# A change to a kernel

A Trainium2 kernel in Tile for eight cores. Each change is traced through the code before it is run; then its result is given, and at the end why.

## The inputs

From the reference program:

~~~python
kernel_name = 'mk_conv_preact_d2_conv_nchw8_71512b'
_drawn_inputs = setup_float32
def setup_float32(seed: int = 0):
    np.random.seed(seed)
    _w = jnp.asarray
    def _rec_inputs():
        import jax
        import jax.numpy as jnp
        _gk = jax.random.key(0)
        x = -9.629e-05 + 1 * jax.random.normal(jax.random.fold_in(_gk, 1), (8, 8, 1024, 1024), jnp.float32)
        return x
    x = _rec_inputs()
    def _L0_conv_setup():
        import jax, jax.numpy as jnp
        import numpy as np
        import math
        B, C_IN, C_OUT = (32, 8, 8)
        H, W = (1024, 1024)
        KH, KW = (3, 3)
        STRIDE = 1
        PAD = 1
        key = jax.random.key(0)
        k1, k2, k3 = jax.random.split(key, 3)
        stdv = math.sqrt(1.0 / (C_IN * KH * KW))
        x = jax.random.normal(k1, (B, C_IN, H, W), dtype=jnp.float32)
        weight = jax.random.uniform(k2, (C_OUT, C_IN, KH, KW), dtype=jnp.float32, minval=-stdv, maxval=stdv)
        bias = jax.random.uniform(k3, (C_OUT,), dtype=jnp.float32, minval=-stdv, maxval=stdv)
        return {'input': x, 'weight': weight, 'bias': bias}
    _L0_conv_all = _L0_conv_setup()
    _L0_conv_in = {k: v for k, v in _L0_conv_all.items() if k in ('weight', 'bias', )}
    del _L0_conv_all
    def _L1_conv_setup():
        import jax, jax.numpy as jnp
        import numpy as np
        key = jax.random.key(0)
        k1, k2, k3 = jax.random.split(key, 3)
        x = jax.random.normal(k1, (16, 8, 1024, 1024), dtype=jnp.float32)
        weight = jax.random.normal(k2, (8, 8, 3, 3), dtype=jnp.float32) * 0.1
        bias = jax.random.normal(k3, (8,), dtype=jnp.float32) * 0.1
        return {'x': x, 'weight': weight, 'bias': bias}
    _L1_conv_all = _L1_conv_setup()
    _L1_conv_in = {k: v for k, v in _L1_conv_all.items() if k in ('weight', 'bias', )}
    del _L1_conv_all
    return {
        "x": x,
        "L0_conv_weight": _L0_conv_in["weight"],
        "L0_conv_bias": _L0_conv_in["bias"],
        "L1_conv_weight": _L1_conv_in["weight"],
        "L1_conv_bias": _L1_conv_in["bias"],
    }
def setup_float32(seed=0):
    import zlib
    import numpy as np
    out = dict(_drawn_inputs(seed))
    spreads = {}
    factors = {}
    for name, (base, spread) in spreads.items():
        noise = np.random.default_rng([zlib.crc32(name.encode()), seed]).standard_normal(out[name].shape)
        drawn = base * np.exp(spread * noise) if base else spread * noise
        out[name] = jnp.asarray(drawn.astype(out[name].dtype))
    for name, factor in factors.items():
        out[name] = (out[name] * factor).astype(out[name].dtype)
    return out
def setup_inputs():
    return {k: jnp.asarray(v).astype(jnp.bfloat16) for k, v in setup_float32(0).items()}
~~~

## The kernel

This version passes the check below.

~~~python
import numpy as np
import concourse.bass as bass
from concourse import mybir
from concourse.expressions import smax, smin
from concourse.libnrt import PhysicalAddress, get_dma_mask_from_physical, logical_to_physical_core_id
BF = mybir.dt.bfloat16
F32 = mybir.dt.float32
A = mybir.ActivationFunctionType
ALU = mybir.AluOpType
ET = mybir.EngineType
AX = mybir.AxisListType
NIMG = 8
NW = 7
NB = 13
ROWS = 146
C = 1024
CP = 1026
RING = 6
NORM = float(2 * 1024 * 1024)
ORDER = list(range(1, 12)) + [0, 12]
B12 = 136
PHYS = [[logical_to_physical_core_id(lg, nid, trn_type="TRN2") for lg in range(128)] for nid in range(2)]
def input_shard_spec():
    return {}
def _tables():
    p = np.arange(128)
    row, ch = p // 8, p % 8
    grp = ch // 2
    onehot = (grp[:, None] == np.arange(4)[None, :]).astype(np.float32)
    core = np.zeros((8, 128, 24), np.float32)
    for pid in range(8):
        w = pid - 1
        m = np.ones((128, 4), np.float32)
        if w == 0:
            m[row < 2, 0] = 0
            m[row < 1, 2] = 0
        if w == NW - 1:
            m[row >= 14, 1] = 0
            m[row == 13, 3] = 0
        core[pid, :, 0:4] = m
        core[pid, :, 4:8] = 1 - m
        if w >= 0:
            hi = 12 if w == NW - 1 else 10
            def own(idx, lo, up):
                j = row - idx
                return ((j >= lo) & (j < up)).astype(np.float32)[:, None] * onehot
            core[pid, :, 8:12] = own(2, 0, 12) * (12 * 1024 / NORM)
            core[pid, :, 12:16] = own(2, 8, hi) * (1024 / NORM)
            core[pid, :, 16:20] = own(1, 0, 12) / NORM
            core[pid, :, 20:24] = own(1, 8, hi) / NORM
    mask = np.zeros((128, 3, 14), np.float32)
    ident = np.zeros((128, 3, 112), np.float32)
    for kh in range(3):
        for o in range(14):
            mask[row - o == kh, kh, o] = 1
    for o in range(14):
        for c in range(8):
            ident[(row == o + 1) & (ch == c), 1, o * 8 + c] = 1
    shared = np.concatenate([mask.reshape(128, -1), ident.reshape(128, -1)], 1)
    sel = np.zeros((1, 4, 128), np.float32)
    for g in range(4):
        sel[0, g, grp == g] = 1
    rep = np.zeros((8, 128), np.float32)
    rep[ch, p] = 1
    return core, shared, sel, rep
def kernel(tc, ins, outs):
    nc = tc.nc
    x, out = ins["x"], outs[0]
    core_np, shared_np, sel_np, rep_np = _tables()
    d_core = nc.inline_tensor(core_np, name="d_core")
    d_shared = nc.inline_tensor(shared_np.astype(np.dtype(mybir.dt.np(BF))), name="d_shared")
    d_sel = nc.inline_tensor(sel_np, name="d_sel")
    d_rep = nc.inline_tensor(rep_np.astype(np.dtype(mybir.dt.np(BF))), name="d_rep")
    GROUPS = [list(range(8))]
    pid = nc.sync.partition_id()
    base = nc.sync.snap(smax(pid - 1, 0) * ROWS)
    from contextlib import ExitStack
    with ExitStack() as es:
        pool = es.enter_context(tc.sbuf_pool(name="big", bufs=1))
        small = es.enter_context(tc.sbuf_pool(name="small", bufs=2))
        psum = es.enter_context(tc.psum_pool(name="psum", bufs=3))
        psmall = es.enter_context(tc.psum_pool(name="psmall", bufs=2))
        es.enter_context(tc.manual_schedule(engines={ET.Pool, ET.SP}))
        X = [pool.tile([128, NB, CP], BF, name=f"x{q}") for q in range(2)]
        Y = [pool.tile([112, NB, CP], BF, name=f"y{q}") for q in range(2)]
        L = [pool.tile([96, NW, CP], BF, name=f"land{q}") for q in range(RING)]
        core = pool.tile([128, 24], F32, name="core")
        shared = pool.tile([128, 42 + 336], BF, name="shared")
        sel = pool.tile([1, 4, 128], F32, name="sel")
        rep = pool.tile([8, 128], BF, name="rep")
        wc = [pool.tile([8, 73], BF, name=f"wc{q}") for q in range(2)]
        T = [pool.tile([128, 3, 112], BF, name="T0"), pool.tile([128, 3, 96], BF, name="T1")]
        bvec = [pool.tile([128, 1], F32, name=f"bv{q}") for q in range(2)]
        eps = pool.tile([128, 1], F32, name="eps")
        junk = pool.tile([128, C], BF, name="junk")
        recv = [pool.tile([1, 8, 8], F32, name=f"recv{q}") for q in range(2)]
        dummy = pool.tile([128, 1], F32, name="dummy")
        nc.vector.memset(eps[:], 1e-5)
        nc.scalar.activation(dummy[:], eps[:], A.Sqrt)
        def load(i):
            xt = X[i % 2]
            xv = x[i].rearrange("c r w -> r c w")
            def go():
                for b in ORDER:
                    if b == 0:
                        nc.sync.dma_start(out=xt[16:128, 0, 1:1025], in_=xv[bass.ds(base, 14)])
                        nc.sync.dma_start(out=xt[0:16, 0, 1:1025], in_=xv[bass.ds(smax(base - 2, 0), 2)])
                    elif b == 12:
                        nc.sync.dma_start(out=xt[0:112, 12, 1:1025], in_=xv[bass.ds(base + (B12 - 2), 14)])
                        nc.sync.dma_start(out=xt[112:128, 12, 1:1025], in_=xv[bass.ds(smin(base + (B12 + 12), 1022), 2)])
                    else:
                        nc.sync.dma_start(out=xt[:, b, 1:1025], in_=xv[bass.ds(base + (12 * b - 2), 16)])
            if i < 2:
                go()
            else:
                with tc.If(pid > 0):
                    go()
        nc.scalar.dma_start(out=core[:], in_=d_core[bass.ds(nc.scalar.partition_id(), 1)].rearrange("a p f -> (a p) f"))
        nc.scalar.dma_start(out=shared[:], in_=d_shared[:])
        nc.scalar.dma_start(out=rep[:], in_=d_rep[:])
        for q, nm in enumerate(("L0", "L1")):
            with nc.allow_non_contiguous_dma(reason="tiny weights"):
                nc.scalar.dma_start(out=wc[q][:, 0:72].rearrange("i (k o) -> i k o", o=8), in_=ins[f"{nm}_conv_weight"][:].rearrange("o i kh kw -> i (kh kw) o"))
                nc.scalar.dma_start(out=wc[q][:, 72:73], in_=ins[f"{nm}_conv_bias"][:].unsqueeze(1))
        nc.scalar.dma_start(out=sel[:], in_=d_sel[:])
        load(0)
        load(1)
        masks = shared[:, 0:42].rearrange("p (k o) -> p k o", k=3)
        ident = shared[:, 42:378].rearrange("p (k m) -> p k m", k=3)
        for q in range(2):
            r = psmall.tile([128, 128], F32, name="r", tag="ps")
            no = 14 if q == 0 else 12
            nc.tensor.matmul(r[:, 0:73], lhsT=rep[:], rhs=wc[q][:], start=True, stop=True)
            nc.vector.tensor_copy(bvec[q][:], r[:, 72:73])
            t = T[q][:].rearrange("p k (o c) -> p k o c", c=8)
            tmp = small.tile([128, 3, no * 8], BF, name="tmp", tag="tmp", bufs=1)
            tv = tmp[:].rearrange("p k (o c) -> p k o c", c=8)
            for kh in range(3):
                mb = masks[:, kh, 0:no].unsqueeze(1).unsqueeze(3).to_broadcast([128, 3, no, 8])
                rb = r[:, kh * 24:kh * 24 + 24].rearrange("p (k c) -> p k c", k=3).unsqueeze(2).to_broadcast([128, 3, no, 8])
                for kw in range(3):
                    nc.vector.tensor_tensor((t if kh == 0 else tv)[:, kw], mb[:, kw], rb[:, kw], ALU.mult)
                if kh:
                    nc.vector.tensor_tensor(T[q][:], T[q][:], tmp[:], ALU.add)
        def stats_x(i):
            xt = X[i % 2]
            bn = small.tile([128, NB, 2, 6], F32, name="bn", tag="bn", bufs=1)
            for b in ORDER:
                for h in range(2):
                    nc.vector.bn_stats(bn[:, b, h, :], xt[:, b, 1 + 512 * h:513 + 512 * h])
            ag = small.tile([128, 2, 2], F32, name="ag", tag="ag")
            nc.vector.bn_aggr(ag[:, 0, :], bn[:, 0:12].rearrange("p a b s -> p (a b s)"))
            nc.vector.bn_aggr(ag[:, 1, :], bn[:, 12].rearrange("p b s -> p (b s)"))
            sq = small.tile([128, 2], F32, name="sq", tag="sq")
            nc.vector.tensor_tensor(sq[:], ag[:, :, 0], ag[:, :, 0], ALU.mult)
            nc.vector.tensor_tensor(ag[:, :, 1], ag[:, :, 1], sq[:], ALU.add)
            return ag
        nx = [0]
        def exchange(ag, k, q):
            g0 = 8 if q == 0 else 16
            pr = psmall.tile([128, 128], F32, name="pr", tag="ps")
            for s in range(2):
                nc.tensor.matmul(pr[0:1, 4 * s:4 * s + 4], lhsT=ag[0:k, 0, s:s + 1], rhs=core[0:k, g0:g0 + 4], start=True, stop=False)
                nc.tensor.matmul(pr[0:1, 4 * s:4 * s + 4], lhsT=ag[0:k, 1, s:s + 1], rhs=core[0:k, g0 + 4:g0 + 8], start=False, stop=True)
            mine = small.tile([1, 8], F32, name="mine", tag="mine")
            nc.vector.tensor_copy(mine[:], pr[0:1, 0:8])
            rv = recv[nx[0] % 2]
            nx[0] += 1
            with tc.collective(replica_groups=GROUPS, shared_outs=[rv[:]], sems=1, stream="st") as cc:
                inc = cc.remote_dma_broadcast_einops(rv[:], mine[:], remote_sem=cc.sems[0], repeat="R p f -> S p R f")
                cc.wait_inc(cc.sems[0], inc, acquire=[rv[:]])
            return rv
        def prep(rv, q, dst):
            kk, mm = (128, 112) if q == 0 else (112, 96)
            pb = psmall.tile([128, 128], F32, name="pb", tag="ps")
            rvv = rv[:].rearrange("p r (s g) -> p r s g", s=2)
            for g in range(4):
                nc.tensor.matmul(pb[:, 0:16], lhsT=sel[0:1, g, :], rhs=rvv[:, :, :, g], start=g == 0, stop=g == 3)
            st = small.tile([128, 8], F32, name="st", tag="st")
            nc.vector.tensor_reduce(out=st[:, 0:2], in_=pb[:, 0:16].rearrange("p (r s) -> p s r", s=2), axis=AX.X, op=ALU.add)
            nc.vector.scalar_tensor_tensor(out=st[:, 2:3], in0=st[:, 0:1], scalar=st[:, 0:1], in1=st[:, 1:2], op0=ALU.mult, op1=ALU.subtract)
            nc.vector.tensor_scalar(st[:, 2:3], st[:, 2:3], -1.0, 0.0, ALU.mult, ALU.max)
            nc.scalar.activation(st[:, 3:4], st[:, 2:3], A.Sqrt, bias=eps[:])
            hl = small.tile([128, 2], BF, name="hl", tag="hl")
            nc.vector.tensor_copy(hl[:, 0:1], st[:, 0:1])
            nc.vector.tensor_copy(dst[0:kk, :, 0:CP:CP - 1], hl[0:kk, 0:1].unsqueeze(2).to_broadcast([kk, NB, 2]))
            nc.vector.tensor_tensor(hl[:, 1:2], st[:, 0:1], hl[:, 0:1], ALU.subtract)
            nc.vector.reciprocal(st[:, 4:5], st[:, 3:4])
            w = small.tile([128, 3, 112], BF, name="w", tag="w")
            nc.vector.scalar_tensor_tensor(out=w[0:kk, :, 0:mm], in0=T[q][0:kk], scalar=st[0:kk, 4:5], in1=ident[0:kk, :, 0:mm], op0=ALU.mult, op1=ALU.add)
            nc.vector.tensor_tensor(st[:, 5:6], bvec[q][:], st[:, 0:1], ALU.add)
            nc.vector.tensor_scalar(st[:, 6:8], core[:, 4 + 2 * q:6 + 2 * q], hl[:, 0:1], None, ALU.mult)
            for j in range(6):
                kw, s = j // 2, j % 2
                nc.tensor.matmul(pb[0:mm, 32:33], lhsT=w[0:kk, kw, 0:mm], rhs=hl[0:kk, s:s + 1], start=j == 0, stop=j == 5)
            c = small.tile([112, 1], F32, name="c", tag="c")
            nc.vector.tensor_tensor(c[0:mm], st[0:mm, 5:6], pb[0:mm, 32:33], ALU.subtract)
            lo, up = (0, 16) if q == 0 else (0, 8)
            nc.vector.tensor_scalar(dst[lo:up, 0, :], dst[lo:up, 0, :], core[lo:up, 2 * q:2 * q + 1], st[lo:up, 6:7], ALU.mult, ALU.add)
            nc.vector.tensor_scalar(dst[96:kk, 12, :], dst[96:kk, 12, :], core[96:kk, 2 * q + 1:2 * q + 2], st[96:kk, 7:8], ALU.mult, ALU.add)
            return w, c
        def conv(w, b, src, q):
            kk, mm = (128, 112) if q == 0 else (112, 96)
            ps = psum.tile([128, C], F32, name="ps", tag="conv")
            for kw in range(3):
                for h in range(2):
                    nc.tensor.matmul(ps[0:mm, h * 512:h * 512 + 512], lhsT=w[0:kk, kw, 0:mm], rhs=src[0:kk, b, h * 512 + kw:h * 512 + kw + 512], start=kw == 0, stop=kw == 2)
            return ps
        def conv0(i, w, c):
            acc = small.tile([112, 2, NB], F32, name="acc", tag="acc")
            for b in ORDER:
                ps = conv(w, b, X[i % 2], 0)
                yb = Y[i % 2][:, b, 1:1025]
                nc.scalar.activation(yb, ps[0:112], A.Identity, bias=c[:], accum_out=acc[:, 0, b:b + 1])
                nc.vector.scalar_tensor_tensor(out=junk[0:112], in0=yb, scalar=1.0, in1=yb, op0=ALU.mult, op1=ALU.mult, accum_out=acc[:, 1, b:b + 1])
            ag = small.tile([112, 2, 2], F32, name="agy", tag="agy")
            nc.vector.tensor_reduce(out=ag[:, 0, :], in_=acc[:, :, 0:12], axis=AX.X, op=ALU.add)
            nc.vector.tensor_copy(ag[:, 1, :], acc[:, :, 12])
            return ag
        def conv1(i, w, c):
            for b in ORDER:
                ps = conv(w, b, Y[i % 2], 1)
                nc.scalar.activation(Y[i % 2][0:96, b, 1:1025], ps[0:96], A.Identity, bias=c[0:96])
        ns = [0]
        def step(i, b):
            k = ns[0]
            ns[0] += 1
            land = L[k % RING]
            plo, pup = (64, 96) if b == 12 else (0, 96)
            with tc.collective(replica_groups=GROUPS, shared_outs=[land[:]], sems=1, stream=f"s{k % 4}") as cc:
                rs = cc.sems[0]
                for arm in tc.SwitchCoreId([ET.Pool], n=256):
                    ph = PHYS[arm.node_id_4 & 1]
                    r = arm.logical % 8
                    root = arm.logical - r
                    tgt = PhysicalAddress.from_phys(ph[root])
                    if r == 0:
                        cc.wait_entry_barrier(synchronizes=[land[:]])
                        inc = sum(bin(get_dma_mask_from_physical(ph[root + s], ph[root])).count("1") for s in range(1, 8))
                        cc.wait_inc(rs, inc, acquire=[land[:]])
                    else:
                        m = get_dma_mask_from_physical(arm.pa.phys, tgt.phys)
                        cc.remote_dma(land[plo:pup, r - 1], Y[i % 2][plo:pup, b], remote_sem=rs, pid=tgt.pnc, routing_id=tgt.rid, dma_engine_mask=m)
            ov = out[i].rearrange("c r w -> r c w")
            with tc.If(pid == 0):
                for s in range(NW):
                    r0 = s * ROWS
                    if b == 12:
                        up = 96 if s == NW - 1 else 80
                        lo = r0 + B12 + 8
                    else:
                        up = 96
                        lo = r0 + 12 * b
                    nc.sync.dma_start(out=ov[lo:lo + (up - plo) // 8], in_=land[plo:up, s, 1:1025])
        w0, c0 = prep(exchange(stats_x(0), 128, 0), 0, X[0])
        agy = conv0(0, w0, c0)
        load(2)
        w1, c1 = prep(exchange(agy, 112, 1), 1, Y[0])
        for i in range(NIMG):
            conv1(i, w1, c1)
            if i + 1 < NIMG:
                agx = stats_x(i + 1)
            for j, b in enumerate(ORDER):
                if i + 1 < NIMG:
                    if j == (6 if i == 0 else 1):
                        w0, c0 = prep(exchange(agx, 128, 0), 0, X[(i + 1) % 2])
                    if j == 9:
                        agy = conv0(i + 1, w0, c0)
                        if i + 3 < NIMG:
                            load(i + 3)
                        w1n, c1n = prep(exchange(agy, 112, 1), 1, Y[(i + 1) % 2])
                step(i, b)
            if i + 1 < NIMG:
                w1, c1 = w1n, c1n
~~~

## The check

Each version is built for the chip and then run in the instruction-level simulator with its race detector on. The run must end, and the outputs must be finite and agree with the reference within bounds. A version can fail by a data race, a semaphore race, a deadlock, NaN or inf, wrong values, a read of memory that it has not written, or a refusal by the build. The simulator fills memory that was never written with NaN and refuses most reads of bytes that still belong to an earlier tile. Tile gives a tile its slot at its first write; tiles of one tag take their slots in the order in which the code first writes them, while other ready work may be reordered; a deadlock over slots is found when the kernel is built.

## Change 1, to the kernel above

~~~diff
--- before.py
+++ after.py
@@ -10,16 +10,43 @@
 ET = mybir.EngineType
 AX = mybir.AxisListType
 NIMG = 8
-NW = 7
-NB = 13
-ROWS = 146
 C = 1024
 CP = 1026
 RING = 6
 NORM = float(2 * 1024 * 1024)
-ORDER = list(range(1, 12)) + [0, 12]
-B12 = 136
 PHYS = [[logical_to_physical_core_id(lg, nid, trn_type="TRN2") for lg in range(128)] for nid in range(2)]
+GROUPS = [list(range(8))]
+class Geo:
+    def __init__(self, rows, nb, col):
+        self.rows, self.nb, self.col = rows, nb, col
+        self.off = 136 if rows == 146 else 116
+        self.own = 8 if rows == 146 else 4
+        self.order = list(range(1, nb - 1)) + [0, nb - 1]
+        ng = rows // 16
+        self.groups = []
+        for g in [*range(1, ng), 0]:
+            self.groups.append((16 * g, 16, self.pieces(16 * g, 16)))
+        if rows % 16:
+            self.groups.append((16 * ng, 4, self.pieces(16 * ng, 4)))
+        else:
+            self.groups.append(self.groups.pop(ng - 2))
+        pos = {b: k for k, b in enumerate(self.order)}
+        self.ready = [max(pos[b] for b, *_ in ps) for _, _, ps in self.groups]
+    def pieces(self, r0, n):
+        out, r = [], r0
+        while r < r0 + n:
+            last = r >= 12 * (self.nb - 1)
+            b = self.nb - 1 if last else r // 12
+            j = r - self.off if last else r % 12
+            k = min(12 - j, r0 + n - r)
+            out.append((b, j, k, r - r0))
+            r += k
+        return out
+G8 = Geo(128, 11, 24)
+G7 = Geo(146, 13, 0)
+ACTPOS = (1, 3, 6, 8)
+def geo(i):
+    return G8 if i < 2 else G7
 def input_shard_spec():
     return {}
 def _tables():
@@ -27,27 +54,31 @@
     row, ch = p // 8, p % 8
     grp = ch // 2
     onehot = (grp[:, None] == np.arange(4)[None, :]).astype(np.float32)
-    core = np.zeros((8, 128, 24), np.float32)
+    core = np.zeros((8, 128, 56), np.float32)
+    def own(idx, lo, up):
+        j = row - idx
+        return ((j >= lo) & (j < up)).astype(np.float32)[:, None] * onehot
     for pid in range(8):
-        w = pid - 1
-        m = np.ones((128, 4), np.float32)
-        if w == 0:
-            m[row < 2, 0] = 0
-            m[row < 1, 2] = 0
-        if w == NW - 1:
-            m[row >= 14, 1] = 0
-            m[row == 13, 3] = 0
-        core[pid, :, 0:4] = m
-        core[pid, :, 4:8] = 1 - m
-        if w >= 0:
-            hi = 12 if w == NW - 1 else 10
-            def own(idx, lo, up):
-                j = row - idx
-                return ((j >= lo) & (j < up)).astype(np.float32)[:, None] * onehot
-            core[pid, :, 8:12] = own(2, 0, 12) * (12 * 1024 / NORM)
-            core[pid, :, 12:16] = own(2, 8, hi) * (1024 / NORM)
-            core[pid, :, 16:20] = own(1, 0, 12) / NORM
-            core[pid, :, 20:24] = own(1, 8, hi) / NORM
+        for g, w, last in ((G7, pid - 1, 6), (G8, pid, 7)):
+            o = g.col
+            m = np.ones((128, 4), np.float32)
+            if w == 0:
+                m[row < 2, 0] = 0
+                m[row < 1, 2] = 0
+            if w == last:
+                m[row >= 14, 1] = 0
+                m[row == 13, 3] = 0
+            core[pid, :, o:o + 4] = m
+            core[pid, :, o + 4:o + 8] = 1 - m
+            if w < 0:
+                continue
+            hi = 12 if g is G8 or w == last else 10
+            core[pid, :, o + 8:o + 12] = own(2, 0, 12) * ((g.nb - 1) * 1024 / NORM)
+            core[pid, :, o + 12:o + 16] = own(2, g.own, hi) * (1024 / NORM)
+            core[pid, :, o + 16:o + 20] = own(1, 0, 12) / NORM
+            core[pid, :, o + 20:o + 24] = own(1, g.own, hi) / NORM
+        core[pid, :, 48:52] = own(2, 0, 12) / NORM
+        core[pid, :, 52:56] = own(2, 0, 12) * ((G8.nb - 1 - len(ACTPOS)) * 1024 / NORM)
     mask = np.zeros((128, 3, 14), np.float32)
     ident = np.zeros((128, 3, 112), np.float32)
     for kh in range(3):
@@ -57,9 +88,8 @@
         for c in range(8):
             ident[(row == o + 1) & (ch == c), 1, o * 8 + c] = 1
     shared = np.concatenate([mask.reshape(128, -1), ident.reshape(128, -1)], 1)
-    sel = np.zeros((1, 4, 128), np.float32)
-    for g in range(4):
-        sel[0, g, grp == g] = 1
+    sel = np.zeros((4, 128), np.float32)
+    sel[grp, p] = 1
     rep = np.zeros((8, 128), np.float32)
     rep[ch, p] = 1
     return core, shared, sel, rep
@@ -67,47 +97,63 @@
     nc = tc.nc
     x, out = ins["x"], outs[0]
     core_np, shared_np, sel_np, rep_np = _tables()
+    bf = np.dtype(mybir.dt.np(BF))
     d_core = nc.inline_tensor(core_np, name="d_core")
-    d_shared = nc.inline_tensor(shared_np.astype(np.dtype(mybir.dt.np(BF))), name="d_shared")
+    d_shared = nc.inline_tensor(shared_np.astype(bf), name="d_shared")
     d_sel = nc.inline_tensor(sel_np, name="d_sel")
-    d_rep = nc.inline_tensor(rep_np.astype(np.dtype(mybir.dt.np(BF))), name="d_rep")
-    GROUPS = [list(range(8))]
+    d_rep = nc.inline_tensor(rep_np.astype(bf), name="d_rep")
     pid = nc.sync.partition_id()
-    base = nc.sync.snap(smax(pid - 1, 0) * ROWS)
+    base7 = nc.sync.snap(smax(pid - 1, 0) * 146)
+    base8 = nc.sync.snap(pid * 128)
     from contextlib import ExitStack
     with ExitStack() as es:
         pool = es.enter_context(tc.sbuf_pool(name="big", bufs=1))
         small = es.enter_context(tc.sbuf_pool(name="small", bufs=2))
         psum = es.enter_context(tc.psum_pool(name="psum", bufs=3))
         psmall = es.enter_context(tc.psum_pool(name="psmall", bufs=2))
-        es.enter_context(tc.manual_schedule(engines={ET.Pool, ET.SP}))
-        X = [pool.tile([128, NB, CP], BF, name=f"x{q}") for q in range(2)]
-        Y = [pool.tile([112, NB, CP], BF, name=f"y{q}") for q in range(2)]
-        L = [pool.tile([96, NW, CP], BF, name=f"land{q}") for q in range(RING)]
-        core = pool.tile([128, 24], F32, name="core")
+        es.enter_context(tc.manual_schedule(engines={ET.Pool, ET.SP, ET.PE, ET.Activation, ET.DVE}))
+        X = [pool.tile([128, 13, CP], BF, name=f"x{q}") for q in range(2)]
+        Y = [pool.tile([112, 13, CP], BF, name=f"y{q}") for q in range(2)]
+        L = [pool.tile([128, 7, CP], BF, name=f"land{q}") for q in range(RING)]
+        core = pool.tile([128, 56], F32, name="core")
         shared = pool.tile([128, 42 + 336], BF, name="shared")
-        sel = pool.tile([1, 4, 128], F32, name="sel")
+        sel = pool.tile([4, 128], F32, name="sel")
         rep = pool.tile([8, 128], BF, name="rep")
         wc = [pool.tile([8, 73], BF, name=f"wc{q}") for q in range(2)]
         T = [pool.tile([128, 3, 112], BF, name="T0"), pool.tile([128, 3, 96], BF, name="T1")]
-        bvec = [pool.tile([128, 1], F32, name=f"bv{q}") for q in range(2)]
+        rs_ = [pool.tile([128, 73], F32, name=f"rs{q}") for q in range(2)]
         eps = pool.tile([128, 1], F32, name="eps")
         junk = pool.tile([128, C], BF, name="junk")
-        recv = [pool.tile([1, 8, 8], F32, name=f"recv{q}") for q in range(2)]
+        junk2 = pool.tile([128, C], BF, name="junk2")
+        zero = pool.tile([128, 512], BF, name="zero")
+        recv = [pool.tile([4, 8, 2], F32, name=f"recv{q}") for q in range(2)]
         dummy = pool.tile([128, 1], F32, name="dummy")
         nc.vector.memset(eps[:], 1e-5)
+        nc.vector.memset(zero[:], 0.0)
+        for q in range(2):
+            nc.gpsimd.memset(X[q][:, G8.nb:13, :], 0.0)
+        nc.scalar.dma_start(out=shared[:], in_=d_shared[:])
+        nc.scalar.dma_start(out=rep[:], in_=d_rep[:])
+        for q, nm in enumerate(("L0", "L1")):
+            with nc.allow_non_contiguous_dma(reason="tiny weights"):
+                nc.scalar.dma_start(out=wc[q][:, 0:72].rearrange("i (k o) -> i k o", o=8), in_=ins[f"{nm}_conv_weight"][:].rearrange("o i kh kw -> i (kh kw) o"))
+                nc.scalar.dma_start(out=wc[q][:, 72:73], in_=ins[f"{nm}_conv_bias"][:].unsqueeze(1))
+        nc.scalar.dma_start(out=core[:], in_=d_core[bass.ds(nc.scalar.partition_id(), 1)].rearrange("a p f -> (a p) f"))
+        nc.scalar.dma_start(out=sel[:], in_=d_sel[:])
         nc.scalar.activation(dummy[:], eps[:], A.Sqrt)
         def load(i):
+            g = geo(i)
+            base = base8 if g is G8 else base7
             xt = X[i % 2]
             xv = x[i].rearrange("c r w -> r c w")
             def go():
-                for b in ORDER:
+                for b in g.order:
                     if b == 0:
                         nc.sync.dma_start(out=xt[16:128, 0, 1:1025], in_=xv[bass.ds(base, 14)])
                         nc.sync.dma_start(out=xt[0:16, 0, 1:1025], in_=xv[bass.ds(smax(base - 2, 0), 2)])
-                    elif b == 12:
-                        nc.sync.dma_start(out=xt[0:112, 12, 1:1025], in_=xv[bass.ds(base + (B12 - 2), 14)])
-                        nc.sync.dma_start(out=xt[112:128, 12, 1:1025], in_=xv[bass.ds(smin(base + (B12 + 12), 1022), 2)])
+                    elif b == g.nb - 1:
+                        nc.sync.dma_start(out=xt[0:112, b, 1:1025], in_=xv[bass.ds(base + (g.off - 2), 14)])
+                        nc.sync.dma_start(out=xt[112:128, b, 1:1025], in_=xv[bass.ds(smin(base + (g.off + 12), 1022), 2)])
                     else:
                         nc.sync.dma_start(out=xt[:, b, 1:1025], in_=xv[bass.ds(base + (12 * b - 2), 16)])
             if i < 2:
@@ -115,120 +161,137 @@
             else:
                 with tc.If(pid > 0):
                     go()
-        nc.scalar.dma_start(out=core[:], in_=d_core[bass.ds(nc.scalar.partition_id(), 1)].rearrange("a p f -> (a p) f"))
-        nc.scalar.dma_start(out=shared[:], in_=d_shared[:])
-        nc.scalar.dma_start(out=rep[:], in_=d_rep[:])
-        for q, nm in enumerate(("L0", "L1")):
-            with nc.allow_non_contiguous_dma(reason="tiny weights"):
-                nc.scalar.dma_start(out=wc[q][:, 0:72].rearrange("i (k o) -> i k o", o=8), in_=ins[f"{nm}_conv_weight"][:].rearrange("o i kh kw -> i (kh kw) o"))
-                nc.scalar.dma_start(out=wc[q][:, 72:73], in_=ins[f"{nm}_conv_bias"][:].unsqueeze(1))
-        nc.scalar.dma_start(out=sel[:], in_=d_sel[:])
         load(0)
         load(1)
         masks = shared[:, 0:42].rearrange("p (k o) -> p k o", k=3)
         ident = shared[:, 42:378].rearrange("p (k m) -> p k m", k=3)
-        for q in range(2):
+        def warm(n):
+            ps = psum.tile([128, C], F32, name="ps", tag="conv")
+            for _ in range(n):
+                nc.tensor.matmul(ps[:, 0:512], lhsT=zero[:, 0:128], rhs=zero[:], start=True, stop=True)
+        def spread(q):
             r = psmall.tile([128, 128], F32, name="r", tag="ps")
+            nc.tensor.matmul(r[:, 0:73], lhsT=rep[:], rhs=wc[q][:], start=True, stop=True)
+            nc.scalar.activation(rs_[q][:], r[:, 0:73], A.Identity)
+        def build(q):
             no = 14 if q == 0 else 12
-            nc.tensor.matmul(r[:, 0:73], lhsT=rep[:], rhs=wc[q][:], start=True, stop=True)
-            nc.vector.tensor_copy(bvec[q][:], r[:, 72:73])
             t = T[q][:].rearrange("p k (o c) -> p k o c", c=8)
             tmp = small.tile([128, 3, no * 8], BF, name="tmp", tag="tmp", bufs=1)
             tv = tmp[:].rearrange("p k (o c) -> p k o c", c=8)
             for kh in range(3):
-                mb = masks[:, kh, 0:no].unsqueeze(1).unsqueeze(3).to_broadcast([128, 3, no, 8])
-                rb = r[:, kh * 24:kh * 24 + 24].rearrange("p (k c) -> p k c", k=3).unsqueeze(2).to_broadcast([128, 3, no, 8])
+                mb = masks[:, kh, 0:no].unsqueeze(2).to_broadcast([128, no, 8])
                 for kw in range(3):
-                    nc.vector.tensor_tensor((t if kh == 0 else tv)[:, kw], mb[:, kw], rb[:, kw], ALU.mult)
+                    rb = rs_[q][:, kh * 24 + kw * 8:kh * 24 + kw * 8 + 8].unsqueeze(1).to_broadcast([128, no, 8])
+                    nc.gpsimd.tensor_tensor((t if kh == 0 else tv)[:, kw], mb, rb, ALU.mult)
                 if kh:
-                    nc.vector.tensor_tensor(T[q][:], T[q][:], tmp[:], ALU.add)
-        def stats_x(i):
-            xt = X[i % 2]
-            bn = small.tile([128, NB, 2, 6], F32, name="bn", tag="bn", bufs=1)
-            for b in ORDER:
-                for h in range(2):
-                    nc.vector.bn_stats(bn[:, b, h, :], xt[:, b, 1 + 512 * h:513 + 512 * h])
+                    nc.gpsimd.tensor_tensor(T[q][:], T[q][:], tmp[:], ALU.add)
+        def bn_new():
+            return small.tile([128, 13, 2, 6], F32, name="bn", tag="bn", bufs=2)
+        def bn_block(i, bn, b):
+            for h in range(2):
+                nc.vector.bn_stats(bn[:, b, h, :], X[i % 2][:, b, 1 + 512 * h:513 + 512 * h])
+        def bn_end(i, bn):
+            nb = geo(i).nb
             ag = small.tile([128, 2, 2], F32, name="ag", tag="ag")
-            nc.vector.bn_aggr(ag[:, 0, :], bn[:, 0:12].rearrange("p a b s -> p (a b s)"))
-            nc.vector.bn_aggr(ag[:, 1, :], bn[:, 12].rearrange("p b s -> p (b s)"))
+            nc.vector.bn_aggr(ag[:, 0, :], bn[:, 0:nb - 1].rearrange("p a b s -> p (a b s)"))
+            nc.vector.bn_aggr(ag[:, 1, :], bn[:, nb - 1].rearrange("p b s -> p (b s)"))
             sq = small.tile([128, 2], F32, name="sq", tag="sq")
             nc.vector.tensor_tensor(sq[:], ag[:, :, 0], ag[:, :, 0], ALU.mult)
             nc.vector.tensor_tensor(ag[:, :, 1], ag[:, :, 1], sq[:], ALU.add)
-            return ag
+            o = geo(i).col
+            return [(ag[:, 0, :], o + 8), (ag[:, 1, :], o + 12)]
         nx = [0]
-        def exchange(ag, k, q):
-            g0 = 8 if q == 0 else 16
+        def exchange(parts):
             pr = psmall.tile([128, 128], F32, name="pr", tag="ps")
-            for s in range(2):
-                nc.tensor.matmul(pr[0:1, 4 * s:4 * s + 4], lhsT=ag[0:k, 0, s:s + 1], rhs=core[0:k, g0:g0 + 4], start=True, stop=False)
-                nc.tensor.matmul(pr[0:1, 4 * s:4 * s + 4], lhsT=ag[0:k, 1, s:s + 1], rhs=core[0:k, g0 + 4:g0 + 8], start=False, stop=True)
-            mine = small.tile([1, 8], F32, name="mine", tag="mine")
-            nc.vector.tensor_copy(mine[:], pr[0:1, 0:8])
+            mine = small.tile([4, 2], F32, name="mine", tag="mine")
+            k = parts[0][0].shape[0]
+            for j, (ap, o) in enumerate(parts):
+                nc.tensor.matmul(pr[0:4, 0:2], lhsT=core[0:k, o:o + 4], rhs=ap, start=j == 0, stop=j == len(parts) - 1)
+            nc.vector.tensor_copy(mine[:], pr[0:4, 0:2])
+            return send_stats(mine)
+        def exchange_y(i, acc):
+            g = geo(i)
+            nb = g.nb
+            pr = psmall.tile([128, 128], F32, name="pr", tag="ps")
+            mine = small.tile([4, 2], F32, name="mine", tag="mine")
+            prv = pr[0:4, 0:2 * nb].rearrange("p (b s) -> p b s", s=2)
+            nc.tensor.matmul(prv[:, 0:nb - 1], lhsT=core[0:112, g.col + 16:g.col + 20], rhs=acc[:, 0:nb - 1, :], start=True, stop=True)
+            nc.tensor.matmul(prv[:, nb - 1], lhsT=core[0:112, g.col + 20:g.col + 24], rhs=acc[:, nb - 1, :], start=True, stop=True)
+            nc.vector.tensor_reduce(out=mine[:], in_=prv.rearrange("p b s -> p s b"), axis=AX.X, op=ALU.add)
+            return send_stats(mine)
+        def send_stats(mine):
             rv = recv[nx[0] % 2]
             nx[0] += 1
             with tc.collective(replica_groups=GROUPS, shared_outs=[rv[:]], sems=1, stream="st") as cc:
                 inc = cc.remote_dma_broadcast_einops(rv[:], mine[:], remote_sem=cc.sems[0], repeat="R p f -> S p R f")
                 cc.wait_inc(cc.sems[0], inc, acquire=[rv[:]])
             return rv
-        def prep(rv, q, dst):
+        def prep(i, rv, q):
+            g = geo(i)
             kk, mm = (128, 112) if q == 0 else (112, 96)
             pb = psmall.tile([128, 128], F32, name="pb", tag="ps")
-            rvv = rv[:].rearrange("p r (s g) -> p r s g", s=2)
-            for g in range(4):
-                nc.tensor.matmul(pb[:, 0:16], lhsT=sel[0:1, g, :], rhs=rvv[:, :, :, g], start=g == 0, stop=g == 3)
-            st = small.tile([128, 8], F32, name="st", tag="st")
+            nc.tensor.matmul(pb[:, 0:16], lhsT=sel[:], rhs=rv[:].rearrange("p r s -> p (r s)"), start=True, stop=True)
+            dst = (X if q == 0 else Y)[i % 2]
+            st = small.tile([128, 8], F32, name="st", tag="st", bufs=4)
             nc.vector.tensor_reduce(out=st[:, 0:2], in_=pb[:, 0:16].rearrange("p (r s) -> p s r", s=2), axis=AX.X, op=ALU.add)
             nc.vector.scalar_tensor_tensor(out=st[:, 2:3], in0=st[:, 0:1], scalar=st[:, 0:1], in1=st[:, 1:2], op0=ALU.mult, op1=ALU.subtract)
             nc.vector.tensor_scalar(st[:, 2:3], st[:, 2:3], -1.0, 0.0, ALU.mult, ALU.max)
             nc.scalar.activation(st[:, 3:4], st[:, 2:3], A.Sqrt, bias=eps[:])
-            hl = small.tile([128, 2], BF, name="hl", tag="hl")
+            hl = small.tile([128, 2], BF, name="hl", tag="hl", bufs=4)
             nc.vector.tensor_copy(hl[:, 0:1], st[:, 0:1])
-            nc.vector.tensor_copy(dst[0:kk, :, 0:CP:CP - 1], hl[0:kk, 0:1].unsqueeze(2).to_broadcast([kk, NB, 2]))
+            nc.vector.tensor_copy(dst[0:kk, 0:g.nb, 0:CP:CP - 1], hl[0:kk, 0:1].unsqueeze(2).to_broadcast([kk, g.nb, 2]))
             nc.vector.tensor_tensor(hl[:, 1:2], st[:, 0:1], hl[:, 0:1], ALU.subtract)
             nc.vector.reciprocal(st[:, 4:5], st[:, 3:4])
-            w = small.tile([128, 3, 112], BF, name="w", tag="w")
-            nc.vector.scalar_tensor_tensor(out=w[0:kk, :, 0:mm], in0=T[q][0:kk], scalar=st[0:kk, 4:5], in1=ident[0:kk, :, 0:mm], op0=ALU.mult, op1=ALU.add)
-            nc.vector.tensor_tensor(st[:, 5:6], bvec[q][:], st[:, 0:1], ALU.add)
-            nc.vector.tensor_scalar(st[:, 6:8], core[:, 4 + 2 * q:6 + 2 * q], hl[:, 0:1], None, ALU.mult)
+            w = small.tile([128, 3, 112], BF, name="w", tag="w", bufs=4)
+            for kw in range(3):
+                nc.vector.scalar_tensor_tensor(out=w[0:kk, kw, 0:mm], in0=T[q][0:kk, kw], scalar=st[0:kk, 4:5], in1=ident[0:kk, kw, 0:mm], op0=ALU.mult, op1=ALU.add)
+            nc.vector.tensor_tensor(st[:, 5:6], rs_[q][:, 72:73], st[:, 0:1], ALU.add)
+            nc.vector.tensor_scalar(st[:, 6:8], core[:, g.col + 4 + 2 * q:g.col + 6 + 2 * q], hl[:, 0:1], None, ALU.mult)
+            return dict(i=i, q=q, w=w, st=st, hl=hl, pb=pb, c=None)
+        def prep_tail(P):
+            i, q, w, st, hl, pb = P["i"], P["q"], P["w"], P["st"], P["hl"], P["pb"]
+            g = geo(i)
+            kk, mm = (128, 112) if q == 0 else (112, 96)
+            dst = (X if q == 0 else Y)[i % 2]
             for j in range(6):
                 kw, s = j // 2, j % 2
                 nc.tensor.matmul(pb[0:mm, 32:33], lhsT=w[0:kk, kw, 0:mm], rhs=hl[0:kk, s:s + 1], start=j == 0, stop=j == 5)
-            c = small.tile([112, 1], F32, name="c", tag="c")
+            c = small.tile([112, 1], F32, name="c", tag="c", bufs=4)
             nc.vector.tensor_tensor(c[0:mm], st[0:mm, 5:6], pb[0:mm, 32:33], ALU.subtract)
             lo, up = (0, 16) if q == 0 else (0, 8)
-            nc.vector.tensor_scalar(dst[lo:up, 0, :], dst[lo:up, 0, :], core[lo:up, 2 * q:2 * q + 1], st[lo:up, 6:7], ALU.mult, ALU.add)
-            nc.vector.tensor_scalar(dst[96:kk, 12, :], dst[96:kk, 12, :], core[96:kk, 2 * q + 1:2 * q + 2], st[96:kk, 7:8], ALU.mult, ALU.add)
-            return w, c
-        def conv(w, b, src, q):
+            l = g.nb - 1
+            m = g.col + 2 * q
+            nc.vector.tensor_scalar(dst[lo:up, 0, :], dst[lo:up, 0, :], core[lo:up, m:m + 1], st[lo:up, 6:7], ALU.mult, ALU.add)
+            nc.vector.tensor_scalar(dst[96:kk, l, :], dst[96:kk, l, :], core[96:kk, m + 1:m + 2], st[96:kk, 7:8], ALU.mult, ALU.add)
+            P["c"] = c
+        def conv(P, b):
+            i, q, w = P["i"], P["q"], P["w"]
+            src = (X if q == 0 else Y)[i % 2]
             kk, mm = (128, 112) if q == 0 else (112, 96)
             ps = psum.tile([128, C], F32, name="ps", tag="conv")
             for kw in range(3):
                 for h in range(2):
                     nc.tensor.matmul(ps[0:mm, h * 512:h * 512 + 512], lhsT=w[0:kk, kw, 0:mm], rhs=src[0:kk, b, h * 512 + kw:h * 512 + kw + 512], start=kw == 0, stop=kw == 2)
+            if P["c"] is None:
+                prep_tail(P)
             return ps
-        def conv0(i, w, c):
-            acc = small.tile([112, 2, NB], F32, name="acc", tag="acc")
-            for b in ORDER:
-                ps = conv(w, b, X[i % 2], 0)
-                yb = Y[i % 2][:, b, 1:1025]
-                nc.scalar.activation(yb, ps[0:112], A.Identity, bias=c[:], accum_out=acc[:, 0, b:b + 1])
-                nc.vector.scalar_tensor_tensor(out=junk[0:112], in0=yb, scalar=1.0, in1=yb, op0=ALU.mult, op1=ALU.mult, accum_out=acc[:, 1, b:b + 1])
-            ag = small.tile([112, 2, 2], F32, name="agy", tag="agy")
-            nc.vector.tensor_reduce(out=ag[:, 0, :], in_=acc[:, :, 0:12], axis=AX.X, op=ALU.add)
-            nc.vector.tensor_copy(ag[:, 1, :], acc[:, :, 12])
-            return ag
-        def conv1(i, w, c):
-            for b in ORDER:
-                ps = conv(w, b, Y[i % 2], 1)
-                nc.scalar.activation(Y[i % 2][0:96, b, 1:1025], ps[0:96], A.Identity, bias=c[0:96])
+        def c0blk(P, acc, b):
+            ps = conv(P, b)
+            yb = Y[P["i"] % 2][:, b, 1:1025]
+            nc.scalar.activation(yb, ps[0:112], A.Identity, bias=P["c"][:], accum_out=acc[:, b, 0:1])
+            nc.vector.scalar_tensor_tensor(out=junk[0:112], in0=yb, scalar=1.0, in1=yb, op0=ALU.mult, op1=ALU.mult, accum_out=acc[:, b, 1:2])
+        def c1blk(P, b):
+            ps = conv(P, b)
+            nc.scalar.activation(Y[P["i"] % 2][0:96, b, 1:1025], ps[0:96], A.Identity, bias=P["c"][0:96])
         ns = [0]
-        def step(i, b):
+        def step(i, grp, split=False):
+            g = geo(i)
+            r0, n, pieces = grp
             k = ns[0]
             ns[0] += 1
             land = L[k % RING]
-            plo, pup = (64, 96) if b == 12 else (0, 96)
-            with tc.collective(replica_groups=GROUPS, shared_outs=[land[:]], sems=1, stream=f"s{k % 4}") as cc:
-                rs = cc.sems[0]
+            yt = Y[i % 2]
+            with tc.collective(replica_groups=GROUPS, shared_outs=[land[:]], sems=2, stream=f"s{k % 4}") as cc:
                 for arm in tc.SwitchCoreId([ET.Pool], n=256):
                     ph = PHYS[arm.node_id_4 & 1]
                     r = arm.logical % 8
@@ -236,39 +299,125 @@
                     tgt = PhysicalAddress.from_phys(ph[root])
                     if r == 0:
                         cc.wait_entry_barrier(synchronizes=[land[:]])
-                        inc = sum(bin(get_dma_mask_from_physical(ph[root + s], ph[root])).count("1") for s in range(1, 8))
-                        cc.wait_inc(rs, inc, acquire=[land[:]])
+                        for q, (a, z) in enumerate(((0, 3), (3, 7))):
+                            inc = sum(bin(get_dma_mask_from_physical(ph[root + s + 1], ph[root])).count("1") for s in range(a, z))
+                            cc.wait_inc(cc.sems[q], inc, acquire=[land[:, a:z]])
                     else:
                         m = get_dma_mask_from_physical(arm.pa.phys, tgt.phys)
-                        cc.remote_dma(land[plo:pup, r - 1], Y[i % 2][plo:pup, b], remote_sem=rs, pid=tgt.pnc, routing_id=tgt.rid, dma_engine_mask=m)
+                        sem = cc.sems[0 if r <= 3 else 1].sem
+                        pcs = [([yt[8 * j:8 * (j + c), b]], [bass.Dst(land[8 * d:8 * (d + c), r - 1], rid=tgt.rid, pnc=tgt.pnc, write_sem=sem)]) for b, j, c, d in pieces]
+                        cc.remote_dma_fused([bass.RemoteDMATransfer(dma_engine_mask=m, pieces=pcs)])
             ov = out[i].rearrange("c r w -> r c w")
+            def store(s):
+                first = (s + 1 if g is G8 else s) * g.rows + r0
+                rows = n if n == 16 or s == 6 else 2
+                nc.sync.dma_start(out=ov[first:first + rows], in_=land[0:8 * rows, s, 1:1025])
+            def local():
+                if g is G8:
+                    for b, j, c, d in pieces:
+                        nc.sync.dma_start(out=ov[r0 + d:r0 + d + c], in_=yt[8 * j:8 * (j + c), b, 1:1025])
             with tc.If(pid == 0):
-                for s in range(NW):
-                    r0 = s * ROWS
-                    if b == 12:
-                        up = 96 if s == NW - 1 else 80
-                        lo = r0 + B12 + 8
-                    else:
-                        up = 96
-                        lo = r0 + 12 * b
-                    nc.sync.dma_start(out=ov[lo:lo + (up - plo) // 8], in_=land[plo:up, s, 1:1025])
-        w0, c0 = prep(exchange(stats_x(0), 128, 0), 0, X[0])
-        agy = conv0(0, w0, c0)
+                local()
+                for s in range(3 if split else 7):
+                    store(s)
+            if split:
+                with tc.If(pid == 0):
+                    for s in range(3, 7):
+                        store(s)
+        spread(0)
+        warm(16)
+        spread(1)
+        bn = bn_new()
+        accx = small.tile([128, 2, len(ACTPOS)], F32, name="accx", tag="accx", bufs=1)
+        g = geo(0)
+        for k, b in enumerate(g.order):
+            if k in ACTPOS:
+                j = ACTPOS.index(k)
+                xb = X[0][:, b, 1:1025]
+                nc.scalar.activation(junk2[:], xb, A.Identity, accum_out=accx[:, 0, j:j + 1])
+                nc.scalar.activation(junk2[:], xb, A.Square, accum_out=accx[:, 1, j:j + 1])
+            else:
+                bn_block(0, bn, b)
+        build(0)
+        warm(12)
+        ag = small.tile([128, 3, 2], F32, name="ag0", tag="ag0", bufs=1)
+        bnp = small.tile([128, G8.nb, 12], F32, name="bnp", tag="bnp", bufs=1)
+        dv = [b for k, b in enumerate(g.order[:-1]) if k not in ACTPOS]
+        for j, b in enumerate(dv):
+            nc.gpsimd.tensor_copy(bnp[:, j, :], bn[:, b].rearrange("p h s -> p (h s)"))
+        nc.vector.tensor_reduce(out=ag[:, 2, :], in_=accx[:], axis=AX.X, op=ALU.add)
+        nc.vector.bn_aggr(ag[:, 0, :], bnp[:, 0:len(dv)].rearrange("p a s -> p (a s)"))
+        nc.vector.bn_aggr(ag[:, 1, :], bn[:, g.nb - 1].rearrange("p b s -> p (b s)"))
+        sq = small.tile([128, 2], F32, name="sq", tag="sq")
+        nc.vector.tensor_tensor(sq[:], ag[:, 0:2, 0], ag[:, 0:2, 0], ALU.mult)
+        nc.vector.tensor_tensor(ag[:, 0:2, 1], ag[:, 0:2, 1], sq[:], ALU.add)
+        rv = exchange([(ag[:, 0, :], 52), (ag[:, 1, :], g.col + 12), (ag[:, 2, :], 48)])
+        bn1 = bn_new()
+        o1 = list(geo(1).order)
+        for _ in range(2):
+            bn_block(1, bn1, o1.pop(0))
+        warm(8)
+        P0 = prep(0, rv, 0)
+        warm(6)
+        build(1)
+        acc = small.tile([112, 13, 2], F32, name="acc", tag="acc")
+        for k, b in enumerate(g.order):
+            c0blk(P0, acc, b)
+            if k in (2, 5, 8):
+                bn_block(1, bn1, o1.pop(0))
         load(2)
-        w1, c1 = prep(exchange(agy, 112, 1), 1, Y[0])
+        rv = exchange_y(0, acc)
+        for _ in range(2):
+            bn_block(1, bn1, o1.pop(0))
+        warm(8)
+        P1 = prep(0, rv, 1)
+        warm(6)
+        bnx = bn1
+        left = o1
         for i in range(NIMG):
-            conv1(i, w1, c1)
-            if i + 1 < NIMG:
-                agx = stats_x(i + 1)
-            for j, b in enumerate(ORDER):
-                if i + 1 < NIMG:
-                    if j == (6 if i == 0 else 1):
-                        w0, c0 = prep(exchange(agx, 128, 0), 0, X[(i + 1) % 2])
-                    if j == 9:
-                        agy = conv0(i + 1, w0, c0)
-                        if i + 3 < NIMG:
-                            load(i + 3)
-                        w1n, c1n = prep(exchange(agy, 112, 1), 1, Y[(i + 1) % 2])
-                step(i, b)
-            if i + 1 < NIMG:
-                w1, c1 = w1n, c1n
+            g = geo(i)
+            todo = list(zip(g.ready, g.groups))
+            done = [0]
+            more = i + 1 < NIMG
+            def c1(n):
+                for _ in range(n):
+                    if done[0] == g.nb:
+                        return
+                    c1blk(P1, g.order[done[0]])
+                    while todo and todo[0][0] <= done[0]:
+                        step(i, todo.pop(0)[1], split=i == 0 and len(todo) == len(g.groups) - 1)
+                    done[0] += 1
+            if more:
+                if i == 0:
+                    c1(2)
+                for b in left:
+                    bn_block(i + 1, bnx, b)
+                rv = exchange(bn_end(i + 1, bnx))
+                c1(2)
+                P0 = prep(i + 1, rv, 0)
+                c1(1)
+                acc = small.tile([112, 13, 2], F32, name="acc", tag="acc")
+                gn = geo(i + 1)
+                if i + 2 < NIMG:
+                    bnx = bn_new()
+                    left = list(geo(i + 2).order)
+                else:
+                    left = []
+                n1 = g.nb - 4 - done[0]
+                sent = 0
+                for k, b in enumerate(gn.order):
+                    c0blk(P0, acc, b)
+                    if left:
+                        bn_block(i + 2, bnx, left.pop(0))
+                    want = (k + 1) * n1 // gn.nb
+                    c1(want - sent)
+                    sent = want
+                if i + 3 < NIMG:
+                    load(i + 3)
+                rv = exchange_y(i + 1, acc)
+                c1(3)
+                P1n = prep(i + 1, rv, 1)
+                c1(99)
+                P1 = P1n
+            else:
+                c1(99)
~~~

### Trace

1. The hunks, in order.
- Constants become `Geo`: G8 (128 rows, 11 blocks, columns from 24) for images 0 and 1, G7 (146, 13, columns from 0) for the rest.
- `_tables`: `core` widens to 56 columns and `sel` becomes [4,128].
- Setup: PE, Activation and DVE join `manual_schedule`. `L` gets 128 partitions. `rs_`, `junk2` and `zero` are new, `recv` is [4,8,2], and X blocks 11 and 12 are zeroed on Pool.
- `load` follows the geometry. `spread`/`build` replace the T loop, and `warm` is new.
- Statistics: split bn helpers, `exchange`, `exchange_y`, `send_stats`. `prep` is split into `prep` and `prep_tail`.
- `step`: 16-row groups, two semaphores, fused remote DMA, local stores.
- The driver is rewritten.

2. Does the geometry cover every row once? For G8, `ng` = 8 gives groups 1..7, 0, and `pop(6)` moves group 7 last. Group 1 (rows 16..31) is (b=1, j=4, k=8, d=0), (2,0,8,8). Group 7 (112..127) is (9,4,8,0), then r=120 >= 120: b=10, j=120-116=4, k=8. For G7, group 8 is (10,8,4,0), (11,0,12,4), and the tail (144,4) is b=12, j=8, k=4. Non-last windows store 2 tail rows and window 6 stores 4, so 6*146+148=1024. `store` adds `s + 1` for G8, and core 0's rows come from `local()`. All rows are covered.

3. Are pieces sent before they are computed? `ready` is the largest position in the order: G8 group 1 at 1, group 0 at pos[0]=9, group 7 at 10. `c1` calls `c1blk` before testing `todo[0][0] <= done[0]`. G7 ends 11, 12. The in-place write touches only its own block. Closed.

4. Loads: G8 block 10 reads base+114 for 14 rows, then `smin(base+128, 1022)`; core 7 clamps 1024 to 1022. Block 9 ends at base+122. All are inside the image.

5. Can never-written bytes be read? Core 0 skips loads from image 2, and G8 fills only blocks 0..10. `nc.gpsimd.memset(X[q][:, G8.nb:13, :], 0.0)` fills 11 and 12 on all 128 partitions and all columns. Y blocks 11 and 12 are read only under G7, after `c0blk` wrote columns 1..1024 and `prep` wrote columns 0 and 1025. Core 0's G7 statistic columns are zero through `continue`, multiplying finite values. `bn` is aggregated only over 0..nb-1. Each closes.

6. Statistic weights. For image 0, `order[:-1]` has 10 blocks; positions 1, 3, 6 and 8 go to ACT, six go to `bnp`. The mean is scaled by (11-1-4)*1024/NORM at column 52; the sums in `ag[:,2]` use 1/NORM at 48; the last block uses column 24+12 with `own` 4..12, rows 120..127. These match the 1024-row total. Image 1 uses 10*1024/NORM. In G7 `hi` stays 10 or 12. Values agree.

7. Does `prep_tail` come too late? It runs after the first block's six matmuls, while masking blocks 0 and nb-1. The first block is always `order[0]` = 1, which neither mask touches. `c` is set before `P["c"]` is read in `c0blk`/`c1blk`. Its mean correction reads `w` and `hl`, not the source. Statistics of the same X were taken before `exchange`. Closed.

8. PSUM: `conv` takes 3*2 banks and `ps` 2, in all 8. In `exchange_y` the second `start=True` clears written-bits of the bank; the Trainium skill's PSUM page says only bits are cleared, not data, and nothing accumulates onto the first group afterwards. In `pb`, columns 0:16 are finished before column 32 opens. `warm` reads zeroed `zero`, and its tile is never read.

9. Slots and deadlock, now that five engines follow code order. Tag `ps` runs pr_x, pb_x, pr_y, pb_y. For i>=1 pb_y stays live into the next trip: pr_x takes pr_y's freed slot, and `c1(2)` runs the tail before the next `prep`. For i=0 `c1(2)` precedes the exchange. `bn` holds bn and bn1, then reuses bn's slot for image 2. `w`, `st`, `hl` and `c` have 4 slots, `acc` 2. Every release precedes its need in code order, so no engine waits on a later instruction of its own.

10. Driver counts. `o1` gives 2+3+2=7 of 11, leaving 4 for i=0. Image 2 has 13 blocks against 11 trips, leaving 2 for the next trip's `for b in left`. At i=0 `done` is 5, n1=2, then 3 and the rest; G7 in steady state has 3, n1=6, then 3 and 1. `load(i+3)` follows the last `c0blk` of i+1, the same X buffer, and the next trip's bn reads come later.

11. Engine legality. `build` on Pool reads `rs_` and `shared`, both SBUF; the GPSIMD page's ban on PSUM is respected because ACT evacuates `r`. `bnp` is SBUF to SBUF. `sel` (4 partitions) against `rv` [4,16] is K=4, fp32 on both sides. T[1] slices are 96 wide, as mm is.

12. Space in bytes per partition: X and Y 4*26676=106704, L 6*14364=86184, together 192888. Core 224, shared 756, sel 512, rep 256, wc 292, T 1248, rs 584, junks 4096, zero 1024, recv 128 and eps/dummy make about 202016. Small: w 2688, bn 1248, tmp 672, bnp 528, the rest about 600, near 5750. The total is about 207800 plus under 1 KiB of padding, below about 208 KiB.

13. Semaphores in `step`: cores 1..3 signal `sems[0]`, 4..7 `sems[1]`. The root sums popcounts for s+1 = 1..3 and 4..7 and acquires land[:, 0:3] and land[:, 3:7], matching windows r-1 = 0..2 and 3..6. Does a fused transfer of two pieces raise the semaphore per piece or per transfer? The root expects one popcount per sender, yet `write_sem` sits in each `Dst`. The printed lines do not define `remote_dma_fused`, so this stays open. One `RemoteDMATransfer` with one engine mask is consistent with one signal per engine.

14. Cross-core order: the root's Pool blocks in a step only on sends emitted at the same place on the other cores, and those need only earlier exchanges. `land` reuse passes `wait_entry_barrier`, and stores on SP precede later loads in queue order without depending on them. No cycle appears.

15. Weighing: geometry, weights, slots, space and first writes close. The riskiest new access is the split land read, closed by the two `wait_inc` counts with `acquire=[land[:, a:z]]`, provided the fused transfer signals once per engine. No certain fault was found; the forecast is a pass, with the semaphore count as the remaining doubt.

Verdict before the run: it passes the check (chance of passing: 70 in 100).

### Result

The version passed the check.

## Why change 1 passed

A near version read memory that it had not written, or went out of bounds:

~~~text
concourse.bass_interp.WorkerFailure: Worker process crashed during simulation: 1 (exit code 1)
Worker 1 raised RuntimeError: Attempt to read data for sbuf tensor x0_110 (id: 6) accessed memory that's uninitialized
~~~

From that version to this one:

~~~diff
--- before.py
+++ after.py
@@ -131,4 +131,6 @@
         nc.vector.memset(eps[:], 1e-5)
         nc.vector.memset(zero[:], 0.0)
+        for q in range(2):
+            nc.gpsimd.memset(X[q][:, G8.nb:13, :], 0.0)
         nc.scalar.dma_start(out=shared[:], in_=d_shared[:])
         nc.scalar.dma_start(out=rep[:], in_=d_rep[:])
~~~

The weak place is core 0's share of `X`. Images 0 and 1 now use `G8`, so `load(0)` and `load(1)` fill blocks 0 to 10 only. From image 2 the geometry is `G7` with 13 blocks, but `load` sits under `with tc.If(pid > 0)`, so on core 0 no DMA ever writes blocks 11 and 12. Core 0 still runs `bn_block`, `prep` and `conv` on them.

In this version `nc.gpsimd.memset(X[q][:, G8.nb:13, :], 0.0)` writes both blocks, all 128 partitions and all 1026 columns, before any use. The zero statistic weights (`if w < 0: continue`) then drop core 0's contribution. Those weights alone would not do, since the read of memory that was never written is itself refused.

The near version differs only in lacking that memset, and it stopped at a read of uninitialised `x0_110`, that is `X[0]`. The likely first read is `bn_stats` of image 2, block 11, on the eleventh pop of `left` in the trip for `i = 0`. The message names neither the instruction nor the block, and its worker number is not shown to be a core number.

The rule comes from the check and the message. The earlier kernel loaded all 13 blocks of images 0 and 1 on every core.

On a chip. No chip run of this version is shown, and a pass in the simulator leaves that open.

The trace in hindsight. The forecast was right. Step 5 decided it: it asked who writes blocks 11 and 12 on core 0, quoted the memset, and noted the zero weights from `continue`.

Step 14 is false in "the root's Pool blocks in a step only on sends": `cc.wait_inc` by default executes nothing and holds no engine; core 0's later accesses to `land[:, a:z]`, the SP stores, wait for the counts. No cycle arises from it either way.

Step 13 left open how `remote_dma_fused` counts its pieces, whose definition is not printed; the pass settles that the announced totals satisfied the checker. Step 15 named the split `land` read as riskiest, while the near version failed on step 5's memory.

To carry over. When a change shrinks what the early loads fill while a later phase still reads the full buffer on a core whose reloads are conditional, list the blocks that core never loads and find the line that writes them first; a zero weight downstream does not make the read sound.
